# A change to a kernel

A Trainium2 kernel in raw Bass. Each change is traced through the code before it is run; then its result is given, and at the end why.

## The inputs

From the reference program:

~~~python
kernel_name = 'mk_macaron_d4_jaxref_r8_278f67'
~~~

The reference program's inputs, by name, type and shape:

~~~text
L0_attn_x: float32 [1, 2048, 128]
L0_attn_Wq: float32 [128, 1024]
L0_attn_Wk: float32 [128, 256]
L0_attn_Wv: float32 [128, 256]
L0_attn_Wconv: float32 [1536, 4]
L0_attn_Wa: float32 [128, 16]
L0_attn_Walpha: float32 [128, 16]
L0_attn_Wb: float32 [128, 4]
L0_attn_A_log: float32 [16]
L0_attn_dt_bias: float32 [16]
L0_attn_norm_w: float32 [64]
L0_attn_Wo: float32 [1024, 128]
L0_ffn_router_w: float32 [8, 128]
L0_ffn_router_b: float32 [8]
L0_ffn_expert_w: float32 [8, 128, 128]
L0_ffn_expert_b: float32 [8, 128]
L1_attn_W_in: float32 [128, 384]
L1_attn_b_in: float32 [384]
L1_attn_W_out: float32 [128, 128]
L1_attn_b_out: float32 [128]
L1_ffn_rw1: float32 [128, 128]
L1_ffn_rb1: float32 [128]
L1_ffn_rw2: float32 [128, 8]
L1_ffn_rb2: float32 [8]
L1_ffn_we1: float32 [8, 128, 512]
L1_ffn_be1: float32 [8, 512]
L1_ffn_we2: float32 [8, 512, 128]
L1_ffn_be2: float32 [8, 128]
L2_attn_guidance_trajectories: float32 [64, 128]
L2_ffn_router_gate: float32 [8, 128]
L2_ffn_w_gate: float32 [8, 512, 128]
L2_ffn_router_up: float32 [8, 128]
L2_ffn_w_up: float32 [8, 512, 128]
L2_ffn_router_down: float32 [8, 512]
L2_ffn_w_down: float32 [8, 128, 512]
L3_attn_a: float32 [128]
L3_attn_b: float32 [128]
L3_attn_w_out: float32 [128, 128]
L3_attn_b_out: float32 [128]
L3_ffn_router_w: float32 [128, 16]
L3_ffn_wg_r: float32 [16, 128, 32]
L3_ffn_wu_r: float32 [16, 128, 32]
L3_ffn_wd_r: float32 [16, 32, 128]
L3_ffn_wg_s: float32 [2, 128, 64]
L3_ffn_wu_s: float32 [2, 128, 64]
L3_ffn_wd_s: float32 [2, 64, 128]
~~~

## The kernel

This version passes the check below. Parts that the changes do not touch are left out, as marked.

~~~python
import numpy as np
import concourse.bass as bass
from concourse import mybir
from contextlib import ExitStack
F32 = mybir.dt.float32
BF16 = mybir.dt.bfloat16
ACT = mybir.ActivationFunctionType
ALU = mybir.AluOpType
AX = mybir.AxisListType
P = 128
D = 128
T = 2048
TB = 512
NB = T // TB
TPB = TB // P
# ... lines 16 to 18 left out
ROUTERS = 2
EXPERTS = 8
SLOT_TILES = 2 * TPB + EXPERTS - 1
# ... lines 22 to 25 left out
        self.sem, self.start = sem, LEAD
    def at(self, n):
        return n + (self.start + 1)
class Later:
    def __init__(self, counter, by):
        self.counter, self.by, self.sem = counter, by, counter.sem
    def at(self, n):
        return self.counter.at(n + self.by)
# ... lines 34 to 46 left out
        self.bank = [psum[:, b * TB:(b + 1) * TB] for b in range(8)]
# ... lines 48 to 506 left out
        at = (i * TPB + j) * ROUTERS + r
        return bass.IndirectOffsetOnAxis(ap=self.d.row[:, n, at:at + 1], axis=0)
    def pool_scatter(self, pool, n, first=0, end=4 * TPB, when=None):
        k, step = self.k, 0
        pool.wait_ge(self.placed.sem, self.placed.at(n))
        pool.wait_ge(self.tokens_out.sem, self.tokens_out.at(n))
        for step in range(first, end):
# ... lines 514 to 528 left out
        self.tiles, self.last, self.base = (t(n, [P, W]) for n in ("tiles", "last", "base"))
# ... lines 530 to 545 left out
        self.tiles, self.last, self.base = (t(n, [P, E]) for n in ("tiles", "last", "base"))
# ... lines 547 to 553 left out
        self.k, self.gather, self.mix, self.turn, self.add, self.added, self.passed = k, gather, mix, turn, add, added, passed
# ... lines 555 to 588 left out
        self.norm = Norm(k, st, self.xn, variance_bank=banks[0], later=norm_later, early=(stage in ("A1", "L1", "L2")),
                         centre_bank=centre_bank, copied_later=copied_later)
# ... lines 591 to 603 left out
    def pe(self, pe, step, n=0):
# ... lines 605 to 635 left out
    def act(self, act, step, n=0):
# ... lines 637 to 665 left out
    def dve(self, dve, step, n=0):
# ... lines 667 to 678 left out
class Opening:
# ... lines 680 to 688 left out
    def clear_slots(self, sp):
        k = self.k
        for rows in k.slot_rows + k.linear_rows[0] + k.linear_rows[1]:
            sp.dma_start(rows.rearrange("(t p) d -> p t d", p=P),
                         k.probs[:, 0:SLOT_TILES * D].rearrange("p (t d) -> p t d", d=D)).then_inc(k.stored, 16)
# ... lines 694 to 699 left out
    def dve(self, dve):
        k, left = self.k, self.expert_b
        dve.wait_ge(self.weights_here, 16)
        for part in range(3):
            dve.tensor_copy(k.expert_b_parts[:, part, :], left)
            dve.drain()
            if part < 2:
                dve.tensor_tensor(self.bias_rest[:, :], left, k.expert_b_parts[:, part, :], ALU.subtract)
                dve.drain()
                left = self.bias_rest[:, :]
# ... lines 710 to 719 left out
        for step in range(steps):
# ... lines 721 to 723 left out
        for step in range(steps):
# ... lines 725 to 727 left out
        for step in range(steps):
# ... lines 729 to 752 left out
def top1_ffn(k, w, loads=(), begun=False, follows=None, opening=None):
    nc, E = k.nc, 8
    with ExitStack() as s:
# ... lines 756 to 759 left out
        norm = Norm(k, st, xn, variance_bank=5)
        route = Route(k, st, "route", E, 1, 1, "all", rows, bias=w["router_b"])
        spread, scale, used = (k.counter(x) for x in ("spread", "scaled", "expert_used"))
        y_ready, x_done = k.counter("y_ready"), k.counter("x_done")
        spread_to = [k.bank[2], k.bank[3], k.bank[6]]
        bank_y = [k.bank[4], k.bank[7]]
        EXPERTS = NB * E
        block = s.enter_context(nc.Block())
        k.loads += len(loads)
        ahead = follows(k, st, later=NB, banks=(5,)) if follows else None
# ... lines 770 to 778 left out
        def _(pe):
# ... lines 780 to 808 left out
            def expert(n, e):
# ... lines 810 to 816 left out
                if e == 0 and n > 1:
                    pe.wait_ge(x_done.sem, x_done.at(n - 2))
# ... lines 819 to 875 left out
        def _(dve):
# ... lines 877 to 904 left out
            def add_to_x(n):
                dve.wait_ge(y_ready.sem, y_ready.at(n))
                xb = k.x[:, bass.ts(n, TB)]
                dve.scalar_tensor_tensor(xb, bank_y[n % 2], 0.5, xb, ALU.mult, ALU.add).then_inc(x_done.sem, 1)
# ... lines 909 to 919 left out
def sorted_silu_ffn(k, w, loads=(), begun=None, follows=None, leave=False):
    nc, C = k.nc, 4
    TILES, RING, LAST, AHEAD = SLOT_TILES, 6, NB * SLOT_TILES - 1, 2
    HIDDEN = (0, 3, 4)
    with ExitStack() as s:
# ... lines 925 to 933 left out
        norm = Norm(k, st, xn, early=True, centre_bank=5)
# ... lines 935 to 938 left out
        slots_turned, slots_out = k.counter("slots_turned"), k.counter("slots_out")
# ... lines 940 to 943 left out
        y_here, y_mixed, y_turned, x_done = (k.counter(x) for x in ("y_here", "y_mixed", "y_turned", "y_added"))
# ... lines 945 to 947 left out
        ahead = follows(k, st, later=NB, centre_bank=5, copied_later=NB, token_bank=5) if follows else None
# ... lines 949 to 959 left out
        def mix(dve, n):
            dve.wait_ge(y_here.sem, dma(y_here, 8 * (n + 1)))
            rows = y_back[:, :, :, :].rearrange("p i j d -> p (i j) d")
            share = d.share[:, n, :, :].rearrange("p i j -> p (i j)").unsqueeze(2).to_broadcast([P, 2 * TPB, D])
            dve.tensor_tensor(rows, rows, share, ALU.mult)
            dve.drain()
            dve.tensor_tensor(y_back[:, 0, :, :], y_back[:, 0, :, :], y_back[:, 1, :, :], ALU.add).then_inc(y_mixed.sem, 1)
        def turn_y(pe, n, bank):
            pe.wait_ge(y_mixed.sem, y_mixed.at(n))
            for j in range(TPB):
                mm = pe.transpose(bank[:, j * P:(j + 1) * P], y_back[:, 0, j, :], k.ident[:, :])
            mm.then_inc(y_turned.sem, 1)
        def add_to_x(dve, n, bank):
            xb = k.x[:, bass.ts(n, TB)]
            dve.wait_ge(y_turned.sem, y_turned.at(n))
            dve.scalar_tensor_tensor(xb, bank[:, :], 0.5, xb, ALU.mult, ALU.add).then_inc(x_done.sem, 1)
        @block.sync
        def _(sp):
            left = list(loads)
# ... lines 979 to 1027 left out
        def _(pool):
            def scatter(n, first, end):
                if n > 1 and first == 0:
                    for here in slots_here:
                        pool.wait_ge(here.sem, dma(here, n - 1))
                route.pool_scatter(pool, n, first, end)
# ... lines 1034 to 1052 left out
        def _(pe):
# ... lines 1054 to 1056 left out
            def prepare(n, step):
                if step == "centre":
                    pe.wait_ge(tok_out.sem, tok_out.at(n - 1))
                    norm.pe_centre(pe, n)
                elif step == "variance":
                    pe.wait_ge(route.placed.sem, route.placed.at(n - 1))
                    norm.pe_variance(pe, n)
                elif step == "spread":
                    norm.pe_spread(pe, n)
                elif step == "hidden":
                    pe.wait_ge(norm.normed.sem, norm.normed.at(n))
                    pe.matmul(k.bank[1][:, :], w["rw1"], xn[:, bass.ts(n, TB)], start=True, stop=True).then_inc(r_pre.sem, 1)
                elif step == "tokens":
                    turn_tokens(n)
                elif step == "logits":
                    pe.wait_ge(r_hid.sem, r_hid.at(n))
                    route.pe_logits(pe, w["rw2"], lambda j: router_hidden[:, j * P:(j + 1) * P])
                elif step == "by_token":
                    route.pe_by_token(pe, n)
                elif step == "rank":
                    route.pe_rank(pe, n)
            def turn_slots(n, group):
                g, a, b = groups[group]
                pe.wait_ge(slots_here[g].sem, dma(slots_here[g], n + 1))
                pe.wait_ge(slots_out.sem, slots_out.at(4 * n + g - 1))
                for t in range(a, b):
                    mm = pe.transpose(k.bank[2][:, (t - a) * P:(t - a + 1) * P], slots[:, t, :], k.ident[:, :])
                mm.then_inc(slots_turned.sem, 1)
            def first_layer(g):
# ... lines 1086 to 1090 left out
                if m % 4 == 0:
                    pe.wait_ge(slots_out.sem, slots_out.at(4 * n + m // 4))
# ... lines 1093 to 1107 left out
            def next_norm(n, step):
                if step == "centre":
                    pe.wait_ge(x_done.sem, x_done.at(n))
# ... lines 1111 to 1119 left out
            for n in range(NB):
                for m in range(TILES):
# ... lines 1122 to 1140 left out
                    elif m == 13 and n == NB - 1:
                        if ahead:
                            pe.wait_ge(ahead.norm.copied.sem, ahead.norm.copied.at(1))
                        pe.wait_ge(x_done.sem, x_done.at(NB - 3))
# ... lines 1145 to 1168 left out
        def _(act):
            def prepare(n, step):
                if step == "centre":
                    norm.act_square(act, n)
                elif step == "variance":
                    norm.act_deviation(act, n)
                elif step == "hidden":
                    act.wait_ge(r_pre.sem, r_pre.at(n))
                    act.activation(router_hidden[:, :], k.bank[1][:, :], ACT.Silu, bias=w["rb1"]).then_inc(r_hid.sem, 1)
                elif step == "tokens":
                    if n > 1:
                        act.wait_ge(put[n % 2].sem, dma(put[n % 2], 8 * (n // 2)))
                    route.act_tokens(act, n, k.bank[5])
                elif step == "logits":
                    route.act_logits_out(act, n)
                elif step == "second":
                    route.act_exp(act, n)
            def out_slots(n, group):
                g, a, b = groups[group]
                act.wait_ge(slots_turned.sem, slots_turned.at(4 * n + g))
                act.activation(turned[:, a:b, :].rearrange("p t c -> p (t c)"), k.bank[2][:, 0:(b - a) * P], ACT.Copy).then_inc(slots_out.sem, 1)
# ... lines 1190 to 1230 left out
        def _(dve):
            def prepare(n, step):
                if step == "invert":
                    norm.dve_invert(dve, n)
                elif step == "norm":
                    norm.dve_norm(dve, n)
                elif step == "first":
                    route.dve_first(dve, n)
                elif step == "second":
                    route.dve_second(dve, n)
# ... lines 1241 to 1294 left out
    k.passed({"router_pre": NB, "router_hidden": NB, "tokens_turned": NB, "tokens_out": NB, "slots_turned": 4 * NB,
              "slots_out": 4 * NB, "hidden_pre": NB * TILES, "hidden_done": NB * TILES * C, "y_ready": NB * TILES,
# ... lines 1297 to 1302 left out
    if leave:
        last = NB - 1
        return Leftover(k, lambda pool, first, end: gather(pool, last, first, end), lambda dve: mix(dve, last), lambda pe, bank: turn_y(pe, last, bank),
                        lambda dve, bank: add_to_x(dve, last, bank), x_done, mixed_passed)
    mixed_passed()
    return None
# ... lines 1309 to 1316 stand in the diff
        slots, ring, back = k.linear_slots, k.linear_out, k.linear_back
        turned = st("turned", [P, 2, 4, P])
        y = st("down_sum", [P, TPB, D])
        inter = k.probs[:, :].rearrange("p (b c t) -> p b c t", b=2, c=C)
        norm = Norm(k, st, xn, early=True, apart=True)
# ... lines 1322 to 1324 left out
        slots_turned, slots_out = k.counter("slots_turned"), k.counter("slots_out")
# ... lines 1326 to 1328 left out
        scaled, mixed, silu, product, inter_turned, inter_out = (
            k.counter("lin_" + x) for x in ("scaled", "mixed", "silu", "inter", "inter_turned", "inter_out"))
        down_made, down_used, y_turned, x_done = (k.counter(x) for x in ("lin_down_made", "lin_down_used", "lin_y_turned", "x_done"))
        block = s.enter_context(nc.Block())
        k.loads += len(loads)
        ahead = follows(k, st, later=0, banks=(7, 1), centre_bank=6, bank=7) if follows else None
        def dma(counter, n):
            return counter.start + 16 * n
        def group_of(n, r, g):
            return (n * ROUTERS + r) * 4 + g
        def group_after(n, m):
            r, t = divmod(m, SLOT_TILES)
            if t % 4 != 1:
                return None
            return (n, r, t // 4 + 1) if t // 4 < 3 else (n, 1, 0) if r == 0 else None
# ... lines 1344 to 1356 stand in the diff
                route.was_put(sp, r, n)
                if n > 0:
                    sp.wait_ge(slots_turned.sem, slots_turned.at(group_of(n - 1, r, 3)))
# ... lines 1360 to 1363 left out
            def store(n, m):
                i = n * TILES + m
                r, t = divmod(m, SLOT_TILES)
# ... lines 1367 to 1371 left out
            for r in range(ROUTERS):
                bring_slots(0, r)
            for n in range(NB):
# ... lines 1375 to 1381 left out
                if n + 1 < NB:
                    for r in range(1 if n == 0 else 0, ROUTERS):
# ... lines 1384 to 1390 left out
        def _(pool):
            def at_tile(n, m):
                pool.wait_ge(made.sem, made.at(n * TILES + m))
            def at_half(n, q):
                pool.wait_ge(down_made.sem, down_made.at(n * HALVES + q))
            def scatter(n, when):
                if n > 1:
                    for here in slots_here[0] + slots_here[1]:
                        pool.wait_ge(here.sem, dma(here, n - 1))
# ... lines 1400 to 1407 stand in the diff
                    if 4 * n + j > 1:
                        pool.wait_ge(inter_turned.sem, inter_turned.at(4 * n + j - 2))
# ... lines 1410 to 1414 left out
            late = begun.scattered < 4 * TPB
            if left:
                left.gather(pool, 0, TPB)
            route.pool_scatter(pool, 0, begun.scattered, 4 * TPB, lambda step: at_tile(0, step - begun.scattered))
# ... lines 1419 to 1428 stand in the diff
            experts = [[None] * SLOT_TILES for _ in range(ROUTERS)]
            def load_experts(n, r, a, b):
                pe.wait_ge(route.placed.sem, route.placed.at(n))
                pe.load(k.pe_tile_regs[r][a:b], d.tile_expert[0:1, n, r * 16 + a:r * 16 + b])
                experts[r][a:b] = [pe.snap(reg, min_val=0, max_val=EXPERTS - 1) for reg in k.pe_tile_regs[r][a:b]]
            def turn_slots(n, r, g):
                q = group_of(n, r, g)
# ... lines 1436 to 1441 stand in the diff
            def expand(n, m):
                i = n * TILES + m
                r, t = divmod(m, SLOT_TILES)
                q = group_of(n, r, t // 4)
                if t % 4 == 0:
# ... lines 1447 to 1453 stand in the diff
                    pe.wait_ge(left.added.sem, left.added.at(NB - 2))
                pe.matmul(k.bank[bank_of(n, m)][:, :], turned[:, q % 2, t % 4, :],
                          w["up" if r else "gate"][:, bass.ds(experts[r][t] * TB, TB)], start=True, stop=True).then_inc(made.sem, 1)
            def turn_inter(n, j):
                pe.wait_ge(product.sem, product.at(4 * n + j))
                if j == 0 and n < 2:
                    pe.wait_ge(route.tokens_out.sem, route.tokens_out.at(n + 2))
                elif (n, j) in ((2, 0), (NB - 1, TPB - 1)):
                    pe.wait_ge(x_done.sem, x_done.at(1 if n == 2 else 2))
                else:
                    pe.wait_ge(inter_out.sem, inter_out.at(4 * n + j - 1))
                for c in range(C):
                    mm = pe.transpose(k.bank[0][:, c * P:(c + 1) * P], back[:, j % 2, 0, c * P:(c + 1) * P], k.ident[:, :])
                mm.then_inc(inter_turned.sem, 1)
            def turn_y(n):
                pe.wait_ge(down_used.sem, down_used.at(n * HALVES + HALVES - 1))
                pe.wait_ge(inter_out.sem, inter_out.at((3, 7, 14, 15)[n]))
                for j in range(TPB):
                    mm = pe.transpose(k.bank[0][:, j * P:(j + 1) * P], y[:, j, :], k.ident[:, :])
                mm.then_inc(y_turned.sem, 1)
# ... lines 1474 to 1480 stand in the diff
                        norm.pe_centre(pe, 2)
# ... lines 1482 to 1488 stand in the diff
                    return
                if step == 0:
                    pe.wait_ge(norm.normed.sem, norm.normed.at(n))
                    route.pe_logits(pe, w["router_gate_up"], lambda j: xn[:, n * TB + j * P:n * TB + (j + 1) * P])
                elif step == 1:
                    route.pe_by_token(pe, n)
                elif step == 2:
# ... lines 1496 to 1518 stand in the diff
                if step:
# ... lines 1520 to 1527 left out
            def down(n, q):
# ... lines 1529 to 1544 stand in the diff
                if n == NB - 2 and ahead:
                    pe.wait_ge(ahead.second.normed.sem, ahead.second.normed.at(1))
                    pe.wait_ge(ahead.route.rows_ready.sem, ahead.route.rows_ready.at(0))
                pe.wait_ge(inter_out.sem, inter_out.at(4 * n + 3))
# ... lines 1549 to 1551 left out
                down_route.pe_logits(pe, *((w["router_down"][:, c, :], lambda j, c=c: inter[:, n % 2, c, j * P:(j + 1) * P])
                                           for c in range(C)))
            load_experts(0, 0, 0, SLOT_TILES)
            for step in range(3):
                route_block(1, step)
            turn_slots(0, 0, 0)
            for kind, n in PHASES:
# ... lines 1559 to 1574 stand in the diff
                            turn_inter(*turn_at[m])
                        if ahead and n == NB - 1:
                            host(m)
                else:
                    for q in range(HALVES):
# ... lines 1580 to 1593 stand in the diff
            def out_slots(n, r, g):
                q = group_of(n, r, g)
                act.wait_ge(slots_turned.sem, slots_turned.at(q))
                act.activation(turned[:, q % 2, 0:tiles_in(g), :].rearrange("p t c -> p (t c)"), k.bank[2][:, 0:tiles_in(g) * P],
                               ACT.Copy).then_inc(slots_out.sem, 1)
            def evict(n, m):
# ... lines 1600 to 1603 left out
                act.activation(ring[:, i % RING, :], k.bank[bank_of(n, m)][:, :], ACT.Copy).then_inc(evicted.sem, 1)
            def scale_gate(n, j):
                act.wait_ge(gathered[j % 2].sem, dma(gathered[j % 2], 4 * (2 * n + j // 2 + 1)))
                act.activation(back[:, j % 2, 0, :], back[:, j % 2, 0, :], ACT.Copy,
                               scale=d.share[:, n, 0, j * ROUTERS:j * ROUTERS + 1]).then_inc(scaled.sem, 1)
# ... lines 1609 to 1611 left out
            def out_inter(n, j):
                act.wait_ge(inter_turned.sem, inter_turned.at(4 * n + j))
# ... lines 1614 to 1622 stand in the diff
                    elif m == 8:
                        norm.act_deviation(act, 2)
            def route_block(n, step):
                if n == NB:
                    return
                if step == 0:
                    route.act_logits_out(act, n)
                elif step == 2:
                    if n > 1:
# ... lines 1632 to 1638 stand in the diff
                if step:
                    ahead.act(act, step)
                if m == 14:
                    ahead.second.act_square(act, 1)
                elif m == 16:
                    ahead.second.act_deviation(act, 1)
            for step in range(3):
                route_block(1, step)
            out_slots(0, 0, 0)
            for kind, n in PHASES:
                if kind == "expand":
                    if n == 1:
                        out_slots(1, 0, 0)
                    mix_at = mixing(n)
                    for m in range(TILES):
# ... lines 1654 to 1656 left out
                        prepare(n, m)
                        if m in mix_at:
# ... lines 1659 to 1666 stand in the diff
                    for q in range(HALVES):
                        if q == 3:
                            down_route.act_logits_out(act, n)
# ... lines 1670 to 1677 stand in the diff
        @block.vector
        def _(dve):
            def mix(n, j):
                gate, gate_second, up, up_second = (back[:, j % 2, i, :] for i in range(4))
                share = lambda i, r: d.share[:, n, i, j * ROUTERS + r:j * ROUTERS + r + 1]
                dve.wait_ge(gathered[j % 2].sem, dma(gathered[j % 2], 4 * (2 * n + j // 2 + 1)))
                dve.tensor_scalar(up, up, share(0, 1), None, ALU.mult)
                dve.wait_ge(scaled.sem, scaled.at(4 * n + j))
                dve.scalar_tensor_tensor(gate, gate_second, share(1, 0), gate, ALU.mult, ALU.add).then_inc(mixed.sem, 1)
                dve.drain()
                dve.scalar_tensor_tensor(up, up_second, share(1, 1), up, ALU.mult, ALU.add)
                dve.drain()
            def multiply(n, j):
                dve.wait_ge(silu.sem, silu.at(4 * n + j))
# ... lines 1692 to 1698 stand in the diff
                for e in range(4):
                    share = down_route.comb[:, j, 4 * half + e:4 * half + e + 1]
                    here = from_bank[:, e * D:(e + 1) * D]
                    dve.drain()
                    if half == 0 and e == 0:
                        last = dve.tensor_scalar(y[:, j, :], here, share, None, ALU.mult)
                    else:
                        last = dve.scalar_tensor_tensor(y[:, j, :], here, share, y[:, j, :], ALU.mult, ALU.add)
                last.then_inc(down_used.sem, 1)
            def add_to_x(n):
                xb = k.x[:, bass.ts(n, TB)]
                dve.wait_ge(y_turned.sem, y_turned.at(n))
# ... lines 1711 to 1738 stand in the diff
                if step:
                    ahead.dve(dve, step)
# ... lines 1741 to 1744 left out
            route.dve_choose(dve, 1)
            for kind, n in PHASES:
# ... lines 1747 to 1765 stand in the diff
                            mix(*mixing_down(n)[q])
                            multiply(*mixing_down(n)[q])
                        if q == 3:
                            for earlier in range(q):
                                use_down(n, earlier)
                        if q > 2:
                            use_down(n, q)
            add_to_x(NB - 1)
# ... lines 1774 to 1776 left out
    if left:
        left.passed()
# ... lines 1779 to 1784 left out
    k.passed({"slots_turned": 4 * ROUTERS * NB, "slots_out": 4 * ROUTERS * NB, "lin_made": NB * TILES, "lin_evicted": NB * TILES,
              "lin_y_turned": NB, "x_done": NB, "lin_down_made": NB * HALVES, "lin_down_used": NB * HALVES})
    k.passed({"lin_" + x: 4 * NB for x in ("scaled", "mixed", "silu", "inter", "inter_turned", "inter_out")})
def shared_routed_ffn(k, w, loads=(), begun=None, follows=None):
    nc, C = k.nc, 4
    C1 = C + 1
    with ExitStack() as s:
# ... lines 1792 to 1797 left out
        norm = Norm(k, st, xn, variance_bank=7)
# ... lines 1799 to 1802 left out
        gate_scaled, used, x_done = k.counter("scaled"), k.counter("expert_used"), k.counter("x_done")
# ... lines 1804 to 1807 left out
        ahead = follows(k, st, later=0, banks=(7,)) if follows else None
# ... lines 1809 to 1812 left out
        def routed(i, step, last=NB - 1):
# ... lines 1814 to 1828 left out
        def _(pe):
# ... lines 1830 to 1843 left out
            def down(i):
                n, c = i // C1, i % C1
                pe.wait_ge(inter_ready.sem, inter_ready.at(i))
                if c == 0:
                    pe.wait_ge(x_done.sem, x_done.at(n - 1))
# ... lines 1849 to 1917 left out
        def _(dve):
# ... lines 1919 to 1928 left out
            def add_to_x(n):
                dve.wait_ge(used.sem, used.at(n * C1 + C))
                xb = k.x[:, n * TB:(n + 1) * TB]
                dve.scalar_tensor_tensor(xb, bank_y[:, :], 0.5, xb, ALU.mult, ALU.add).then_inc(x_done.sem, 1)
# ... lines 1933 to 1956 left out
def scan_attention(k, w, follows):
    nc = k.nc
    with ExitStack() as s:
# ... lines 1960 to 1963 left out
        norm = Norm(k, st, driven, variance_bank=5)
        tanh_done, scanned = k.counter("scan_input"), k.counter("scanned")
        y_ready, x_done = k.counter("y_ready"), k.counter("x_done")
        block = s.enter_context(nc.Block())
        ahead = follows(k, st, later=0, banks=(7, 7), centre_bank=3)
# ... lines 1969 to 1972 left out
        def _(pe):
            def project(n):
                pe.wait_ge(scanned.sem, scanned.at(n))
                pe.wait_ge(x_done.sem, x_done.at(n - 2))
# ... lines 1977 to 1983 left out
            pe.wait_ge(x_done.sem, x_done.at(0))
# ... lines 1985 to 2009 left out
        def _(dve):
# ... lines 2011 to 2015 left out
            def add_to_x(n):
                dve.wait_ge(y_ready.sem, y_ready.at(n))
                xb = k.x[:, n * TB:(n + 1) * TB]
                dve.scalar_tensor_tensor(xb, k.bank[2 + n % 2 * 4][:, :], w["b_out"], xb, ALU.add,
                                         ALU.add).then_inc(x_done.sem, 1)
# ... lines 2021 to 2040 left out
def window_attention(k, w, follows=None):
    nc, G, NT = k.nc, 64, T // P
    V = P + G
    with ExitStack() as s:
# ... lines 2045 to 2066 left out
        ahead = follows(k, junk_st, later=0, norm_later=0, banks=(7, 7), centre_bank=6, bank=7, token_bank=6)
# ... lines 2068 to 2070 left out
        def two_banks(b, at=0):
# ... lines 2072 to 2074 left out
        def of(t, b):
# ... lines 2076 to 2166 left out
        def _(act):
# ... lines 2168 to 2170 left out
            def deviate(b):
# ... lines 2172 to 2176 left out
                act.activation(of(rstd, b), of(var, b), ACT.Sqrt, scale=1.0 / D, bias=k.ln_eps[:, :]).then_inc(deviation.sem, 1)
            def magnitude(b):
# ... lines 2179 to 2183 left out
                act.activation(of(mag, b), of(mag_sq, b), ACT.Sqrt).then_inc(mag_ready.sem, 1)
            def exponentials(b):
                for t in range(TPB):
                    i = tile(b, t)
                    last = act.activation(parts[:, i, P:V], parts[:, i, P:V], ACT.Exp, scale=along[:, i:i + 1],
                                          accum_out=total[:, i:i + 1])
                last.then_inc(exped.sem, 1)
            def mix(b):
                act.wait_ge(sum_ready.sem, sum_ready.at(b))
                for t in range(TPB):
                    i = tile(b, t)
                    last = act.activation(mixed[:, i, :], two_banks(b)[:, t, 0:V], ACT.Copy, scale=wsum[:, i:i + 1])
                last.then_inc(mixed_ready.sem, 1)
# ... lines 2197 to 2225 left out
        def _(dve):
# ... lines 2227 to 2238 left out
            def normalise(b):
# ... lines 2240 to 2243 left out
                for t in range(TPB):
                    i = tile(b, t)
                    last = dve.tensor_scalar(xn[:, i, :], two_banks(b)[:, t, 0:V], rstd[:, i:i + 1], None, ALU.mult)
                last.then_inc(xn_ready.sem, 1)
# ... lines 2248 to 2250 left out
            def values(b):
# ... lines 2252 to 2259 left out
                for t in range(TPB):
                    i = tile(b, t)
                    last = dve.tensor_scalar(parts[:, i, P:V], parts[:, i, P:V], blend[:, i:i + 1], None, ALU.mult)
                last.then_inc(values_ready.sem, 1)
            def invert_sums(b):
# ... lines 2265 to 2267 left out
                dve.reciprocal(of(wsum, b), of(wsum, b)).then_inc(sum_ready.sem, 1)
            def add_to_x(b):
                dve.wait_ge(out_ready.sem, out_ready.at(b))
                xb = k.x[:, b * TB:(b + 1) * TB]
                dve.tensor_tensor(xb, k.bank[4][:, :], xb, ALU.add).then_inc(done.sem, 1)
# ... lines 2273 to 2316 left out
def softmax_attention(k, w, scratch, follows=None):
    nc = k.nc
    HEADS, HD, GH = 16, 8, 4
# ... lines 2320 to 2329 left out
    with ExitStack() as s:
# ... lines 2331 to 2342 left out
        norm = Norm(k, early, xn, early=True)
# ... lines 2344 to 2375 left out
        ahead = follows(k, Carve(k.big_low[:, 0:8 * TB]), later=0, banks=(1, 6), apart=6, token_bank=0, copied_later=NB) if follows else None
# ... lines 2377 to 2382 left out
        with nc.Block() as block:
# ... lines 2384 to 2472 left out
            def _(pool):
# ... lines 2474 to 2482 left out
                def split_max(i):
# ... lines 2484 to 2486 left out
                    left = neg_max[:, :]
                    for part in range(3):
                        pool.tensor_copy(max_parts[:, part * n:(part + 1) * n], left)
                        pool.drain()
                        if part < 2:
                            pool.tensor_tensor(max_rest[:, :], left, max_parts[:, part * n:(part + 1) * n], ALU.subtract)
                            pool.drain()
                            left = max_rest[:, :]
                    pool.drain().then_inc(max_split.sem, 1)
                def values(g):
# ... lines 2497 to 2499 left out
                    for half in range(2):
                        at = slice(half * KT // 2, (half + 1) * KT // 2)
                        last = pool.tensor_tensor(v_group[g % 2][:, at, :, 0:HD],
                                                  v_all[half][:, :, g * 32:(g + 1) * 32].rearrange("p t (h d) -> p t h d", d=HD),
                                                  bias.unsqueeze(1).to_broadcast([P, KT // 2, GH, HD]), ALU.add)
                    last.then_inc(v_ready.sem, 1)
# ... lines 2506 to 2538 left out
            def _(pe):
                def item(n, which):
# ... lines 2541 to 2551 left out
                    into = k.bank[2 + at % 4]
                    tokens = xn[:, n * TB:(n + 1) * TB]
                    if which < 2:
                        pe.matmul(into[:, :], w["row_k" if which == 0 else "row_q"], tokens, start=True, stop=True).then_inc(row_pre.sem, 1)
                    elif which < 4:
                        pe.matmul(into[:, :], w["qk"][:, which - 2, :], tokens, start=True, stop=True).then_inc(pre.sem, 1)
# ... lines 2558 to 2645 left out
                for i in range(STEPS):
                    for m in range(TILES_OF):
# ... lines 2648 to 2654 left out
                        if h == 2:
                            if kt == PROJECT_AT + 1 and more:
                                if i > 0:
                                    pe.wait_ge(x_done.sem, x_done.at(i - 1))
# ... lines 2659 to 2755 left out
            def _(dve):
# ... lines 2757 to 2761 left out
                def row_highest(m):
                    i, hp, qt, kb = pair_at(m)
                    dve.wait_ge(row_scores.sem, row_scores.at(m))
                    into = highest[:, i % 2, :, kb:kb + 1].rearrange("p (h q) o -> p h (q o)", q=TPB)[:, 2 * hp:2 * hp + 2, qt:qt + 1]
                    dve.tensor_reduce(into, k.row_pair[hp].rearrange("p (h t) -> p h t", h=2), AX.X, ALU.max).then_inc(row_max.sem, 1)
# ... lines 2767 to 2781 left out
                def add_to_x(i):
                    dve.wait_ge(y_ready.sem, y_ready.at(i))
                    xb = k.x[:, i % QB * TB:(i % QB + 1) * TB]
                    if i // QB < GROUPS - 1:
                        last = dve.tensor_tensor(xb, k.bank[7][:, :], xb, ALU.add)
                    else:
                        last = dve.scalar_tensor_tensor(xb, k.bank[7][:, :], w["out_bias"], xb, ALU.add, ALU.add)
                    last.then_inc(x_done.sem, 1)
# ... lines 2790 to 2836 left out
class GateTables:
# ... lines 2838 to 2910 left out
    def sp_keep(self, sp, i):
        sp.wait_ge(self.dve_step.sem, self.dve_step.at(3 * i + 2))
        for rows, t in zip(self.by_head, (self.since, self.steps)):
            sp.dma_start(rows[self.of(i), :, :].rearrange("c h t -> (c h) t"), t[:, i, :]).then_inc(self.rows_kept.sem, 16)
# ... lines 2915 to 2919 left out
class ChunkTiles:
    def __init__(self, k, scratch, by_head):
        G, R, HD, PAIRS = 4, 4, 64, 2
# ... lines 2923 to 2969 left out
    TILES, KTILE = 12, 8
    st = Carve(k.big_high[:, 0:TAPS_AT])
    ring = [st(f"xn{b}", [P, 3 + TB]) for b in range(2)]
    norm = Norm(k, st, None, ring=[xn[:, 3:] for xn in ring])
# ... lines 2974 to 3162 left out
def run_chunks(k, w, tables, tiles, follows):
    nc = k.nc
    G, R, HD, PAIRS = 4, 4, 64, 2
# ... lines 3166 to 3175 left out
     o_turned, oT_ready, y_ready, x_done) = (k.counter(n) for n in names)
# ... lines 3177 to 3191 left out
        ahead = follows(k, local, later=0, norm_later=0, banks=(7, 1), centre_bank=6, bank=4)
        ahead.second.bank0 = k.bank[0]
# ... lines 3194 to 3529 left out
            def add_to_x(c):
                dve.wait_ge(y_ready.sem, y_ready.at(c))
                xb = k.x[:, bass.ts(c, CH)]
                dve.tensor_tensor(xb, k.bank[7][:, 0:CH], xb, ALU.add).then_inc(x_done.sem, 1)
# ... lines 3534 to 3645 left out
            "before": np.triu(np.full((P, P), 1 / P, f), 1), "tile_no": np.tile(np.arange(16, dtype=f)[None], (P, 1)),
# ... lines 3647 to 3726 left out
    where, at = {}, 0
# ... lines 3728 to 3739 left out
        step = -(-cols // pieces) if cols > pieces * P else cols
# ... lines 3741 to 3748 left out
def build(nc, dram, where, x_in, x_out, stages=STAGES):
    with ExitStack() as stack:
# ... lines 3751 to 3778 left out
        k.centre, k.mean, k.ident, k.ln_eps, k.before, k.tile_no = (
            piece("const", n) for n in ("centre", "mean", "ident", "ln_eps", "before", "tile_no"))
# ... lines 3781 to 3808 left out
        here, weights_here, x_here, select_here = (stack.enter_context(nc.semaphore(n)) for n in (
# ... lines 3810 to 3914 left out
~~~

## The check

Each version is built for the chip and then run in the instruction-level simulator with its race detector on. The run must end, and the outputs must be finite and agree with the reference within bounds. A version can fail by a data race, a semaphore race, a deadlock, NaN or inf, wrong values, a read of memory that it has not written, or a refusal by the build. The simulator fills memory that was never written with NaN and refuses most reads of bytes that still belong to an earlier tile.

## Change 1, to the kernel above

~~~diff
--- before.py
+++ after.py
@@ -1309,8 +1309,9 @@
 def sorted_linear_ffn(k, w, loads=(), begun=None, follows=None, left=None):
     nc, C, HALVES, RING = k.nc, 4, 2 * TPB, 6
     TILES = ROUTERS * SLOT_TILES
+    ROUTE_AT, RANK_STEP = (-3, 0, 15, 0), (5, 5, 5, 7)
     PHASES = (("expand", 0), ("expand", 1), ("down", 0), ("expand", 2), ("down", 1), ("expand", 3), ("down", 2), ("down", 3))
-    BANKS = 5
+    BANKS, DOWN_BANKS, TURN_AFTER = 5, ((2, 3, 4, 5, 6, 7, 3, 4), (2, 5, 6, 7, 3, 4, 2, 5)), 5
     with ExitStack() as s:
         st = lambda name, shape, dt=F32: s.enter_context(nc.sbuf_tensor(k.fresh(name), shape, dt))
         xn, d = k.xn, k.linear_desk
@@ -1344,13 +1345,19 @@
         def tiles_in(g):
             return min(4, SLOT_TILES - 4 * g)
         def mixing(n):
-            return {12: (n - 1, 0), 17: (n - 1, 1), 25: (n - 1, 2)} if n > 0 else {}
+            at = {0: (), NB - 2: (14, 20, 27)}.get(n, (10, 18, 26))
+            return {m: (n - 1, j) for j, m in enumerate(at)}
         def mixing_down(n):
-            last = {3: (NB - 1, 0), 4: (NB - 1, 1), 6: (NB - 1, 2)} if n == NB - 2 else {}
-            return {1: (n, TPB - 1), **last}
+            last = {NB - 2: {2: (NB - 1, 0), 5: (NB - 1, 1)}, NB - 1: {0: (NB - 1, 2)}}
+            return {**last.get(n, {}), 1: (n, TPB - 1)}
+        def turning(n):
+            late = [mixing(n + 1)[m] for m in mixing(n + 1) if m + TURN_AFTER >= TILES] if n + 1 < NB else []
+            return {**{q + 1: of for q, of in mixing_down(n).items()}, **{0: of for of in late}}
         def bank_of(n, m):
-            return 3 + m % (3 if ahead and n == NB - 1 else BANKS)
-        last_half = lambda bank: max(q for q in range(HALVES) if 3 + q % BANKS == bank)
+            return 3 + (m + 2) % (3 if ahead and n == NB - 1 else BANKS)
+        def down_bank(n, q):
+            return DOWN_BANKS[n == NB - 1][q]
+        last_half = lambda n, bank: max(q for q in range(HALVES) if down_bank(n, q) == bank)
         @block.sync
         def _(sp):
             def bring_slots(n, r):
@@ -1400,8 +1407,8 @@
                 route.pool_scatter(pool, n, 0, 4 * TPB, when)
             def gather(n, when):
                 step = 0
-                for j, r in ((0, 0), (1, 0), (0, 1), (1, 1), (2, 0), (2, 1), (3, 0), (3, 1)):
-                    if j < 2:
+                for j, r in ((j, r) for j in range(TPB) for r in range(ROUTERS)):
+                    if j == 0:
                         for i in range(RING):
                             upto = [t for t in range(SLOT_TILES * (r + 1)) if t % RING == i]
                             pool.wait_ge(stored[i].sem, dma(stored[i], n * TILES // RING + len(upto)))
@@ -1419,10 +1426,11 @@
             scatter(1, lambda step: at_tile(0, 8 + step * 4 // 3 if late else 4 + step * 8 // 5))
             for n in range(1, NB):
                 gather(n - 1, lambda step: at_tile(n, min(2 * step, TILES - 1)))
-                if n + 1 < NB:
-                    scatter(n + 1, lambda step: at_half(n - 1, step // 2 - 1) if step > 1 else None)
                 if left and n == 1:
                     left.gather(pool, TPB, 2 * TPB)
+                    scatter(n + 1, lambda step: at_half(n - 1, step * 3 // 8))
+                elif n + 1 < NB:
+                    scatter(n + 1, lambda step: at_half(n - 1, step // 2 - 1) if step > 1 else None)
             gather(NB - 1, lambda step: at_half(NB - 2, step // 2 - 1) if step > 1 else None)
         @block.tensor
         def _(pe):
@@ -1436,6 +1444,8 @@
                 pe.wait_ge(slots_here[r][g].sem, dma(slots_here[r][g], n + 1))
                 if q > 0:
                     pe.wait_ge(slots_out.sem, slots_out.at(q - 1))
+                if n > 1 and (r, g) == (0, 0):
+                    pe.wait_ge(down_used.sem, down_used.at((n - 2) * HALVES))
                 for t in range(tiles_in(g)):
                     mm = pe.transpose(k.bank[2][:, t * P:(t + 1) * P], slots[:, r, 4 * g + t, :], k.ident[:, :])
                 mm.then_inc(slots_turned.sem, 1)
@@ -1447,7 +1457,7 @@
                     pe.wait_ge(slots_out.sem, slots_out.at(q))
                 width = 3 if ahead and n == NB - 1 else BANKS
                 if m < BANKS and n > 1:
-                    pe.wait_ge(down_used.sem, down_used.at((n - 2) * HALVES + last_half(bank_of(n, m))))
+                    pe.wait_ge(down_used.sem, down_used.at((n - 2) * HALVES + last_half(n - 2, bank_of(n, m))))
                 if n == 1 or m >= width:
                     pe.wait_ge(evicted.sem, evicted.at(i - width))
                 if left and i == 2:
@@ -1474,7 +1484,7 @@
             def prepare(n, m):
                 if n == 2:
                     last_norm(m)
-                route_block(n + 1, m - (-3 if n == 0 else 11 if n == 2 else 0))
+                route_block(n + 1, m - ROUTE_AT[n])
                 if n == 0:
                     if m == 6:
                         pe.wait_ge(route.tokens_out.sem, route.tokens_out.at(1))
@@ -1482,7 +1492,7 @@
                     elif m == 8:
                         pe.wait_ge(route.placed.sem, route.placed.at(1))
                         norm.pe_variance(pe, 2)
-                    elif m == 10:
+                    elif m == 12:
                         norm.pe_spread(pe, 2)
             def route_block(n, step):
                 if n == NB:
@@ -1496,23 +1506,23 @@
                     if n > 1:
                         pe.wait_ge(norm.copied.sem, norm.copied.at(n))
                     route.pe_tokens(pe, n, k.bank[0], xn)
-                elif step == 5:
+                elif step == RANK_STEP[n]:
                     route.pe_rank(pe, n)
             def last_norm(m):
-                if m == 1:
-                    turn_y(0)
-                elif left and m == 3:
+                if left and m == 1:
                     pe.wait_ge(down_route.shifted.sem, down_route.shifted.at(0))
                     left.turn(pe, k.bank[1])
-                elif m == 5:
+                elif m == 6:
+                    turn_y(0)
+                elif m == 8:
                     if left:
                         left.wait(pe)
                     pe.wait_ge(x_done.sem, x_done.at(0))
                     norm.pe_centre(pe, 3)
-                elif m == 7:
+                elif m == 10:
                     pe.wait_ge(down_route.shifted.sem, down_route.shifted.at(0))
                     norm.pe_variance(pe, 3)
-                elif m == 9:
+                elif m == 13:
                     norm.pe_spread(pe, 3)
             def host(m):
                 step = {5: "centre", 8: "variance", 11: "spread", 15: "logits", 17: "by_token", 24: "turn"}.get(m)
@@ -1529,16 +1539,20 @@
                 j, half = divmod(q, 2)
                 if half == 0:
                     pe.wait_ge(inter_out.sem, inter_out.at(4 * n + j))
-                if q >= BANKS:
-                    pe.wait_ge(down_used.sem, down_used.at(n * HALVES + q - BANKS))
+                bank = down_bank(n, q)
+                mine = [earlier for earlier in range(q) if down_bank(n, earlier) == bank]
+                if mine:
+                    pe.wait_ge(down_used.sem, down_used.at(n * HALVES + mine[-1]))
                 elif n == NB - 1:
-                    pe.wait_ge(down_used.sem, down_used.at((n - 1) * HALVES + last_half(3 + q)))
+                    pe.wait_ge(down_used.sem, down_used.at((n - 1) * HALVES + last_half(n - 1, bank)))
+                elif bank == 2:
+                    pe.wait_ge(slots_out.sem, slots_out.at(group_of(n + 1, 1, 3)))
                 else:
-                    into = [m for m in range(TILES) if bank_of(n + 1, m) == 3 + q]
+                    into = [m for m in range(TILES) if bank_of(n + 1, m) == bank]
                     if into:
                         pe.wait_ge(evicted.sem, evicted.at((n + 1) * TILES + into[-1]))
                 for c in range(C):
-                    mm = pe.matmul(k.bank[3 + q % BANKS][:, :], inter[:, n % 2, c, j * P:(j + 1) * P],
+                    mm = pe.matmul(k.bank[bank][:, :], inter[:, n % 2, c, j * P:(j + 1) * P],
                                    w["down"][:, c, half * TB:(half + 1) * TB], start=(c == 0), stop=(c == C - 1))
                 mm.then_inc(down_made.sem, 1)
             def down_logits(n):
@@ -1559,16 +1573,16 @@
                 if kind == "expand":
                     if n == 1:
                         turn_slots(1, 0, 0)
-                    turn_at = {m + 3: of for m, of in mixing(n).items()}
+                    turn_at = {m + TURN_AFTER: of for m, of in mixing(n).items()}
                     for m in range(TILES):
-                        if m in (3, 7, 11):
-                            load_experts(n, 1, (m - 3) // 4 * 5, (m - 3) // 4 * 5 + 5)
-                        elif m in (20, 24, 28) and n + 1 < NB:
-                            load_experts(n + 1, 0, (m - 20) // 4 * 5, (m - 20) // 4 * 5 + 5)
+                        if m < SLOT_TILES and m % 2 == 0:
+                            load_experts(n, 1, m, min(m + 2, SLOT_TILES))
+                        elif n == 0 and m >= SLOT_TILES and m % 2:
+                            load_experts(1, 0, m - SLOT_TILES, min(m - SLOT_TILES + 2, SLOT_TILES))
                         if group_after(n, m):
                             turn_slots(*group_after(n, m))
                         expand(n, m)
-                        if n == 3 and m == 2:
+                        if n == 3 and m == 6:
                             turn_y(1)
                         prepare(n, m)
                         if m in turn_at:
@@ -1580,14 +1594,16 @@
                         if q == 3:
                             down_logits(n)
                         down(n, q)
+                        if n + 2 < NB and q < 5:
+                            load_experts(n + 2, 0, 3 * q, 3 * q + 3)
+                        if n + 2 < NB and q == 6:
+                            turn_slots(n + 2, 0, 0)
                         if q == 3:
                             down_route.pe_by_token(pe, n)
                         elif q == 0 and n == NB - 1:
                             turn_y(n - 1)
-                        if q == 6 and n + 2 < NB:
-                            turn_slots(n + 2, 0, 0)
-                        if q - 1 in mixing_down(n):
-                            turn_inter(*mixing_down(n)[q - 1])
+                        if q in turning(n):
+                            turn_inter(*turning(n)[q])
             turn_y(NB - 1)
         @block.scalar
         def _(act):
@@ -1614,9 +1630,9 @@
                 act.activation(inter[:, n % 2, :, j * P:(j + 1) * P], k.bank[0][:, :].rearrange("p (c t) -> p c t", c=C),
                                ACT.Copy).then_inc(inter_out.sem, 1)
             def prepare(n, m):
-                if n == 2 and m in (5, 7):
-                    (norm.act_square if m == 5 else norm.act_deviation)(act, 3)
-                route_block(n + 1, m - (-3 if n == 0 else 11 if n == 2 else 0))
+                if n == 2 and m in (8, 10):
+                    (norm.act_square if m == 8 else norm.act_deviation)(act, 3)
+                route_block(n + 1, m - ROUTE_AT[n])
                 if n == 0:
                     if m == 6:
                         norm.act_square(act, 2)
@@ -1632,7 +1648,7 @@
                         for r in range(ROUTERS):
                             route.was_put(act, r, n - 2)
                     route.act_tokens(act, n, k.bank[0])
-                elif step == 3:
+                elif step == RANK_STEP[n] - 2:
                     route.act_exp(act, n)
             def host(m):
                 step = {5: "square", 8: "deviation", 15: "logits", 19: "exp", 24: "rows"}.get(m)
@@ -1659,8 +1675,8 @@
                             scale_gate(*mix_at[m])
                         if m - 1 in mix_at:
                             silu_gate(*mix_at[m - 1])
-                        if m - 3 in mix_at:
-                            out_inter(*mix_at[m - 3])
+                        if m - TURN_AFTER in mix_at:
+                            out_inter(*mix_at[m - TURN_AFTER])
                         if ahead and n == NB - 1:
                             host(m)
                 else:
@@ -1670,8 +1686,8 @@
                             down_route.act_exp(act, n)
                         if q == 6 and n + 2 < NB:
                             out_slots(n + 2, 0, 0)
-                        if q - 1 in mixing_down(n):
-                            out_inter(*mixing_down(n)[q - 1])
+                        if q in turning(n):
+                            out_inter(*turning(n)[q])
                         if q in mixing_down(n):
                             scale_gate(*mixing_down(n)[q])
                             silu_gate(*mixing_down(n)[q])
@@ -1692,7 +1708,7 @@
                 dve.tensor_tensor(back[:, j % 2, 0, :], back[:, j % 2, 0, :], back[:, j % 2, 2, :], ALU.mult).then_inc(product.sem, 1)
             def use_down(n, q):
                 j, half = divmod(q, 2)
-                from_bank = k.bank[3 + q % BANKS]
+                from_bank = k.bank[down_bank(n, q)]
                 dve.wait_ge(down_made.sem, down_made.at(n * HALVES + q))
                 if q == 0 and n > 0:
                     dve.wait_ge(y_turned.sem, y_turned.at(n - 1))
@@ -1711,28 +1727,26 @@
                 dve.scalar_tensor_tensor(xb, k.bank[0][:, :], 0.5, xb, ALU.mult, ALU.add).then_inc(x_done.sem, 1)
             def prepare(n, m):
                 if n == 2:
-                    if m == 1:
+                    if left and m == 1:
+                        left.add(dve, k.bank[1])
+                    elif m == 6:
                         add_to_x(0)
-                    elif left and m == 2:
-                        left.mix(dve)
-                    elif left and m == 4:
-                        left.add(dve, k.bank[1])
-                    elif m == 7:
+                    elif m == 10:
                         norm.dve_invert(dve, 3)
-                    elif m == 9:
+                    elif m == 13:
                         norm.dve_norm(dve, 3)
-                step = m - (-3 if n == 0 else 11 if n == 2 else 0)
+                step = m - ROUTE_AT[n]
                 if n + 1 < NB:
                     if step == 1:
                         route.dve_choose(dve, n + 1)
-                    elif step == 4:
+                    elif step == RANK_STEP[n + 1] - 1:
                         route.dve_weigh(dve, n + 1)
-                    elif step == 5:
+                    elif step == RANK_STEP[n + 1]:
                         route.dve_place(dve, n + 1)
                 if n == 0:
                     if m == 8:
                         norm.dve_invert(dve, 2)
-                    elif m == 10:
+                    elif m == 12:
                         norm.dve_norm(dve, 2)
             def host(m):
                 step = {9: "invert", 12: "norm", 18: "choose", 20: "weigh"}.get(m)
@@ -1747,19 +1761,21 @@
                 if kind == "expand":
                     mix_at = mixing(n)
                     for m in range(TILES):
-                        prepare(n, m)
-                        if n == 3 and m == 2:
-                            add_to_x(1)
                         if m in mix_at:
                             mix(*mix_at[m])
                         if m - 2 in mix_at:
                             multiply(*mix_at[m - 2])
+                        prepare(n, m)
+                        if n == 3 and m == 6:
+                            add_to_x(1)
                         if ahead and n == NB - 1:
                             host(m)
                 else:
                     for q in range(HALVES):
                         if n == NB - 1 and q == 1:
                             add_to_x(n - 1)
+                        if left and n == 0 and q == 2:
+                            left.mix(dve)
                         if q == 3:
                             down_route.dve_weights(dve, n)
                         if q in mixing_down(n):
~~~

### Trace

1. Inventory, in diff order.
   - Constants ROUTE_AT, RANK_STEP, DOWN_BANKS and TURN_AFTER=5 are added.
   - `mixing`, `mixing_down`, new `turning`, `bank_of` (shifted by 2), `down_bank` and `last_half` change trips and PSUM banks 2 to 7.
   - Pool: gather order becomes j-major. `left.gather` goes before `scatter(2)`, whose `when` changes.
   - PE `turn_slots` gains a `down_used` wait for bank 2, and `expand` waits with the new `last_half`.
   - PE `prepare`, `route_block` and `last_norm` trips move (banks 0, 1).
   - `down` picks banks from a table.
   - `load_experts` is split differently. `turn_y(1)` moves to m=6.
   - The PE down loop uses `turning(n)`.
   - ACT: the same trip moves for norm, exp and `out_inter`.
   - DVE: `use_down` bank, prepare trips, mix before prepare, and `left.mix` in down 0 at q=2.

2. Tables by hand, with TPB=4, NB=4, SLOT_TILES=15, TILES=30, HALVES=8.
   - `mixing(1)` = {10:(0,0), 18:(0,1), 26:(0,2)}.
   - `mixing(2)` = {14:(1,0), 20:(1,1), 27:(1,2)}.
   - `mixing(3)` = {10:(2,0), 18:(2,1), 26:(2,2)}.
   - The turns fall at m+5. The third one (31, 32, 31) is past 29 and so is late.
   - `turning(0)` = {0:(0,2), 2:(0,3)} and `turning(1)` = {0:(1,2), 2:(1,3)}.
   - `turning(2)` = {0:(2,2), 2:(2,3), 3:(3,0), 6:(3,1)}.
   - `turning(3)`: `mixing_down(3)` is {0:(3,2), 1:(3,3)}, giving {1:(3,2), 2:(3,3)}.
   Every (n,j) is turned once, in ascending order. ACT `out_inter` uses the same tables.

3. Expert registers. In expand n, even m from 0 to 14 load row 1 tiles m, m+1, which are first used at m=15. In expand 0, odd m from 15 to 29 load row 0 of block 1 while only row 1 is read. In down 0 and 1, q=0..4 load all 15 tiles of block n+2. Its `placed` comes from expand n+1: for block 3, step 7 is m=22 on DVE. All of that is earlier than down 1, so the loads cannot stall for ever.

4. Is bank 2 safe now that `down(n,0)` writes it? For n<3, `pe.wait_ge(slots_out.sem, slots_out.at(group_of(n + 1, 1, 3)))` orders it after ACT's last read. The next slot transposes, at q=6, wait `down_used.at((n - 2) * HALVES)`. DVE supplies that in its q=3 trip, which needs only the by-token turn PE issued at q=3. Closed, without a cycle.

5. Other down banks. For n<3 the row is (2,3,4,5,6,7,3,4): q=6 waits for q=1 and q=7 for q=2. For n=3 the row is (2,5,6,7,3,4,2,5): q=0..5 wait for down 2's q=0,3,4,5,6,7, then q=6 waits for its own q=0 and q=7 for q=1. In down 2 banks 6 and 7 are met at q=4 and q=5, after `down_logits` has waited for `ahead.second.normed` and `ahead.route.rows_ready`. Expand 2 trips m=0..4 use banks 5,6,7,3,4 and wait for down 0 halves 3,4,5,6,7. In expand 1, m=0 uses bank 5, as did block 0's m=25, which is `evicted.at(i-5)`. These match.

6. Pool. In the new order `j == 0` still waits for the stores of each r before its first gather, and four increments per j still meet `4 * (2 * n + j // 2 + 1)`, going by the consumer's count. Gather (1,2) waits `inter_turned.at(4)`, given by PE at expand 2 m=19, before the mix at m=27. Gather (3,3) waits `inter_turned.at(13)`, PE's turn at down 2 q=6. If a scatter has 16 steps, `step * 3 // 8` reaches half 5 at most, and half 5 precedes `turn_slots(2,0,0)` at q=6. `left.mix` in down 0 needs the left gather, now issued before scatter 2. No cycle is visible in these.

7. Bank 0, early part. `turn_y(0)` at expand 2 m=6 waits `inter_out` index 3, turned in down 0 at q=2. Tokens for block 3 go at m=17 and `turn_inter(1,0)` at m=19 waits `tokens_out.at(3)`, supplied by ACT at m=17. `turn_y(1)` at expand 3 m=6 waits index 7, turned at down 1 q=2. `turn_inter(2,0)` at m=15 then waits `x_done.at(1)`, from DVE at m=6. Sound so far.

8. Bank 0, the end. The untouched line in `turn_y` is `pe.wait_ge(inter_out.sem, inter_out.at((3, 7, 14, 15)[n]))`. For n=2 it asks for index 14, which is 4*3+2, block 3 part 2. With `at(n)` = n + start + 1, fifteen increments are needed. When is `turn_y(2)` issued? The line is `elif q == 0 and n == NB - 1: turn_y(n - 1)`, so in down 3 at q=0. Where was part (3,2) turned before? The old `mixing_down(2)` had 6:(3,2), turned at q=7 of down 2, ahead of that wait. Now `mixing_down(2)` stops at (3,1), and (3,2) is mixed at down 3 q=0.

9. PE program order there, from step 2:
   - down 2 q=6: `turn_inter(3,1)`, index 13.
   - down 3 q=0: `down(3,0)`, then `turn_y(2)`, waiting for index 14.
   - down 3 q=1: `down(3,1)`, then `turn_inter(3,2)`, the only source of index 14's transpose.

   On ACT, `out_inter(3,2)` waits `inter_turned.at(14)`, whose only increment is in `turn_inter(3,2)`. PE cannot pass its own blocked wait to reach it, for matmuls keep program order on that engine and a wait holds the queue. Can another increment fill the count? Only `out_inter` increments `inter_out`, once per (n,j), and `k.passed` counts 4*NB. Only indices 0 to 13 exist by then, fourteen increments, so the wait stays one short.

10. Does some guard skip this? `turn_y(2)` is unconditional in down 3; neither `ahead` nor `left` gates it. DVE also stalls: `add_to_x(2)` at q=1 waits `y_turned.at(2)`, and `multiply(3,3)` comes after it. The cycle is PE on ACT's `out_inter(3,2)`, and ACT on PE's `turn_inter(3,2)`.

11. Remaining places. DVE's mix before prepare at expand 2 m=16 waits for ACT's silu at m=15, which needs nothing from prepare m=16. RANK_STEP is indexed at most by 3: DVE guards with `n + 1 < NB`, and PE and ACT return at `n == NB`. Lines inside `Norm` and `Route` are left out, so their internal banks cannot be followed.

12. Weighing. Bank reuse and the Pool order close on printed waits. The wait for `inter_out` index 14 ahead of its own producer on the same PE queue fails on every schedule. No printed race precedes it. The forecast is a deadlock in the last down phase of `sorted_linear_ffn`, with PE held in `turn_y(2)`.

Verdict before the run: it deadlocks (chance of passing: 3 in 100).

### Result

The version deadlocked.

~~~text
DeadlockException: Deadlock detected!
simulate(): machine quiescent with 39 timeline(s) still parked — deadlock:
  core 0 I-26123: parked on SemWait { wait: SyncWait { sync_type: semaphore, id: 188, ant_name: Some("neg_made_or_lin_inter_out"), wait_mode: sem_ge_imm, wait_value: Some(35), wait_reg: None }, receive_overhead_ns: 29 }
  core 0 I-26757: parked on SemWait { wait: SyncWait { sync_type: semaphore, id: 186, ant_name: Some("ones_made_or_lin_inter_turned"), wait_mode: sem_ge_imm, wait_value: Some(20), wait_reg: None }, receive_overhead_ns: 8 }
[cut]
~~~

## Trying a fix

Steps 8 to 10 found this. The wait for 35 on lin_inter_out is PE's `turn_y(2)`, index 14; the wait for 20 on lin_inter_turned is ACT's `out_inter(3,2)`. `turn_y(2)` must follow `turn_inter(3,2)` and precede `turn_inter(3,3)`, whose printed `x_done.at(2)` wait protects bank 0.

~~~diff
--- before.py
+++ after.py
@@ -1601,5 +1601,5 @@
                         if q == 3:
                             down_route.pe_by_token(pe, n)
-                        elif q == 0 and n == NB - 1:
+                        elif q == 2 and n == NB - 1:
                             turn_y(n - 1)
                         if q in turning(n):
~~~

At down 3 q=2, `turn_y(2)` follows part (3,2), turned at q=1, so index 14 arrives. DVE multiplied (3,2) at q=0, before `add_to_x(2)`; afterwards it makes (3,3), while PE's turn of (3,3) waits for `x_done`. `down(3,2)` needs only earlier counts. Bank 0 and `y` stay ordered, without a new cycle. The remaining risk is a race or second stall in left-out `Norm`, `Route` or hosted work, hidden until now. Chance of passing: 77 in 100.

The patched version passed the check.

The run confirms that waiting after part (3,2) is turned lets the program end; it was not run on a chip. The starts of the two counters are not printed, so the values 35 and 20 alone do not give index 14; the code's order and the patched run do. The patch cures the fault. It also adds an order: `add_to_x(n - 1)`, still at q=1, holds DVE before `mix(3,3)` until `down(3,2)` is issued. "must follow `turn_inter(3,2)` and precede `turn_inter(3,3)`" holds only while both printed waits stay: by the printed code (not run), q=0 also serves with index 13 and the `x_done` wait moved to (3,2).

## Why change 1 failed

The rule is that on an in-order queue a wait must not stand ahead of the call that leads to its count. It comes from the code's order. Before the change, trip q=7 of down 2 turned part (3,2), and that phase order alone protected index 14. A chip would hang too (not run): the Trainium skill on debugging hangs lists unsatisfiable semaphore waits as a cause.

The trace in hindsight. The forecast of the trace was right, by the true cause. Steps 8 and 9 decided it.

Step 4, "needs only the by-token turn PE issued at q=3", is false: `use_down(n, 0)` also waits on `down_made`, and for n > 0 on `y_turned.at(n - 1)`. `turn_y(0)` in expand 2 supplies that for n=1, so the closure stands.

Step 11, "DVE's mix before prepare at expand 2 m=16 waits for ACT's silu", names the wrong call: mix runs at m=14, and at m=16 it is `multiply(1,0)` that waits on silu.

Step 6 assumed 16 scatter steps, which `end=4 * TPB` supports. Step 11 left `Norm` and `Route` internals open; the patched version's pass shows no fault there in the simulator.

To carry over. When a part of a pipeline, or a wait for it, is moved, list every wait whose count includes that part, with a hard-coded index or a computed one, and check that on each in-order queue that holds both, the call that leads to the count still comes before the wait.
